# A change to a kernel

A Trainium2 kernel in Tile for eight cores. Each change is traced through the code before it is run; then its result is given, and at the end why.

## The inputs

From the reference program:

~~~python
kernel_name = 'mk_conv_attn_hybrid_d2_conv_nchw2048_r4_cdaf0f'
~~~

The reference program's inputs, by name, type and shape, before any split over the cores:

~~~text
x: bfloat16 [8, 512, 16, 16]
L0_conv_cfc_w: bfloat16 [512, 3]
L0_conv_bn_w: bfloat16 [512]
L0_conv_bn_b: bfloat16 [512]
L1_attn_w_q: bfloat16 [512, 512]
L1_attn_w_k: bfloat16 [512, 512]
L1_attn_w_v: bfloat16 [512, 512]
L1_attn_w_o: bfloat16 [512, 512]
L1_ffn_gate_w: bfloat16 [8, 512]
L1_ffn_wg: bfloat16 [8, 512, 256]
L1_ffn_wu: bfloat16 [8, 512, 256]
L1_ffn_wd: bfloat16 [8, 256, 512]
L1_ffn_sg: bfloat16 [512, 512]
L1_ffn_su: bfloat16 [512, 512]
L1_ffn_sd: bfloat16 [512, 512]
~~~

## The kernel

This version passes the check below.

~~~python
import numpy as np
import concourse.bass as bass
from concourse import mybir
F32 = mybir.dt.float32
BF16 = mybir.dt.bfloat16
ALU = mybir.AluOpType
ACT = mybir.ActivationFunctionType
AX = mybir.AxisListType
NT = 33
GRID = np.round(0.5 * np.sinh(np.linspace(-1, 1, NT + 1) * np.arcsinh(130.0)) * 64) / 64
SC = float(1.0 / np.sqrt(32.0) / 30.0)
BIG = 1e12
def input_shard_spec():
    return {"x": (("core_a", "core_b", "hbm"), None, None, None)}
def _const_table():
    w = np.diff(GRID)
    first = lambda a: np.concatenate([a[:1], np.diff(a), [0.0]])
    dT = np.concatenate([GRID[:1], np.diff(GRID)])
    dT[-1] = 0.0
    rows = np.concatenate([GRID, dT, first(NT / w)[: NT + 1], first(w / NT**3)[: NT + 1], np.arange(NT + 1)])
    rows = np.repeat(rows.reshape(1, -1), 128, 0)
    ph = np.repeat(np.array([[0.5, 0.5, 0.5, 0.5, -0.5]]), 128, 0)
    return np.concatenate([rows, ph], 1).astype(np.float32)
def kernel(tc, ins, outs):
    nc = tc.nc
    out = outs[0]
    tab = _const_table()
    NC_ = tab.shape[1]
    V, G, A, PE = nc.vector, nc.gpsimd, nc.scalar, nc.tensor
    with (
        tc.sbuf_pool(name="sb", bufs=1) as sb,
        tc.sbuf_pool(name="moe", bufs=4) as mp,
        tc.psum_pool(name="ps", bufs=1) as ps,
        tc.manual_schedule(
            engines={
                mybir.EngineType.PE,
                mybir.EngineType.Activation,
                mybir.EngineType.DVE,
                mybir.EngineType.Pool,
            }
        ),
    ):
        _cnt = [0]
        def T(shape, dt, name):
            return sb.tile(shape, dt, name=name)
        def PP(tag="a", bufs=4, dt=F32):
            _cnt[0] += 1
            n = 512 if dt == F32 else 1024
            return ps.tile([128, n], dt, name=f"p{tag}{_cnt[0]}", tag=tag, bufs=bufs)
        def GU(dt=F32):
            return PP("gu", 3, dt)
        xt = T([128, 4, 256], BF16, "xt")
        nc.sync.dma_start(out=xt[:], in_=ins["x"].rearrange("b (p k) h w -> p (b k) (h w)", k=4))
        ct = T([128, NC_], F32, "ct")
        nc.sync.dma_start(out=ct[:], in_=nc.inline_tensor(tab, name="ctab")[:, :])
        wnat = {}
        wna = [sb.tile([128, 2, 2048], BF16, name=f"wna{i}", tag=f"wn{i}") for i in range(2)]
        for n in ("q", "k", "v"):
            wnat[n] = wna["qkv".index(n) // 2][:, "qkv".index(n) % 2, :].rearrange("p (g i) -> p g i", g=4)
            nc.sync.dma_start(out=wnat[n], in_=ins["L1_attn_w_" + n].rearrange("(g p) i -> p g i", p=128))
        cw3 = T([128, 4, 3], BF16, "cw3")
        nc.sync.dma_start(out=cw3[:], in_=ins["L0_conv_cfc_w"].rearrange("(p k) j -> p k j", k=4))
        bnw = T([128, 4], BF16, "bnw")
        bnb = T([128, 4], BF16, "bnb")
        nc.sync.dma_start(out=bnw[:], in_=ins["L0_conv_bn_w"].rearrange("(p k) -> p k", k=4))
        nc.sync.dma_start(out=bnb[:], in_=ins["L0_conv_bn_b"].rearrange("(p k) -> p k", k=4))
        wnat["o"] = wna[1][:, 1, :].rearrange("p (g i) -> p g i", g=4)
        nc.sync.dma_start(out=wnat["o"], in_=ins["L1_attn_w_o"].rearrange("(p k) i -> p k i", k=4))
        gwn = T([8, 512], BF16, "gwn")
        nc.sync.dma_start(out=gwn[:], in_=ins["L1_ffn_gate_w"][:, :])
        sgu = {}
        for n in ("sg", "su"):
            sgu[n] = T([128, 4, 512], BF16, n)
            nc.sync.dma_start(out=sgu[n][:], in_=ins["L1_ffn_" + n].rearrange("(p k) i -> p k i", k=4))
        sd = T([128, 4, 512], BF16, "sd")
        nc.sync.dma_start(out=sd[:], in_=ins["L1_ffn_sd"].rearrange("(t p) h -> p t h", p=128))
        wg, wu, wd = [], [], []
        for e in range(8):
            wg.append(T([128, 4, 256], BF16, f"wg{e}"))
            wu.append(T([128, 4, 256], BF16, f"wu{e}"))
            wd.append(T([128, 2, 512], BF16, f"wd{e}"))
            nc.sync.dma_start(out=wg[e][:], in_=ins["L1_ffn_wg"][e].rearrange("(p k) i -> p k i", k=4))
            nc.sync.dma_start(out=wu[e][:], in_=ins["L1_ffn_wu"][e].rearrange("(p k) i -> p k i", k=4))
            nc.sync.dma_start(out=wd[e][:], in_=ins["L1_ffn_wd"][e].rearrange("(t p) h -> p t h", p=128))
        thr0, dT, dI, dW, iota = [ct[:, i * (NT + 1) : (i + 1) * (NT + 1)] for i in range(5)]
        pexp = ct[:, 5 * (NT + 1) : 5 * (NT + 1) + 5]
        mhalf = pexp[:, 4:5]
        warm = T([128, 1], F32, "warm")
        G.memset(warm[:], 0.0)
        A.activation(warm[:], warm[:], ACT.Tanh)
        onesb = T([128, 128], BF16, "onesb")
        G.memset(onesb[:], 1.0)
        identf = T([128, 128], F32, "identf")
        G.memset(identf[:], 1.0)
        G.affine_select(identf[:], identf[:], [[-1, 128]], ALU.is_equal, 0.0, base=0, channel_multiplier=1)
        ident = identf[:]
        bdt = T([128, 32, 4], F32, "bdt")
        G.memset(bdt[:], 1.0 / 4096.0)
        G.affine_select(bdt[:], bdt[:], [[-4, 32], [0, 4]], ALU.is_ge, 0.0, base=0, channel_multiplier=1)
        G.affine_select(bdt[:], bdt[:], [[4, 32], [0, 4]], ALU.is_ge, 0.0, base=3, channel_multiplier=-1)
        bd = bdt[:].rearrange("p a b -> p (a b)")
        identb = T([128, 128], BF16, "identb")
        G.tensor_copy(identb[:], ident)
        onesm = T([128, 128], BF16, "onesm")
        G.memset(onesm[:], 1.0 / 512.0)
        maskb = T([128, 128], BF16, "maskb")
        G.memset(maskb[:], 0.0)
        G.affine_select(maskb[:], maskb[:], [[-1, 128]], ALU.is_ge, -1e30, base=0, channel_multiplier=1)
        vaug = [T([128, 16, 33], BF16, f"va{i}") for i in range(2)]
        for i in range(2):
            G.memset(vaug[i][:, :, 32:33], 1.0)
        def dummy(n):
            d = PP("y", 1)
            for _ in range(n):
                PE.matmul(d[:, 0:128], lhsT=onesb[:], rhs=onesb[:], start=True, stop=True, skip_group_check=True)
        st = T([128, 2, 4], F32, "st")
        U01 = T([128, 2, 4], F32, "U01")
        U = T([128, 3, 4], F32, "U")
        junk = T([128, 256], BF16, "junk")
        for k in range(4):
            A.activation(junk[:], xt[:, k, :], ACT.Square, accum_out=st[:, 1, k : k + 1])
        V.tensor_reduce(out=st[:, 0, :], in_=xt[:], axis=AX.X, op=ALU.add)
        V.tensor_reduce(out=U01[:, 1, :], in_=xt[:], axis=AX.X, op=ALU.max)
        gst = PP()
        PE.matmul(gst[:, 0:8], lhsT=bd, rhs=st[:].rearrange("p a k -> p (a k)"), start=True, stop=True)
        pw = T([128, 5], F32, "pw")
        cv = T([128, 4], F32, "cv")
        V.scalar_tensor_tensor(cv[:], st[:, 0, :], -1.0 / 256.0, st[:, 0, :], ALU.mult, ALU.mult)
        V.tensor_scalar(U01[:, 0, :], st[:, 0, :], 1.0 / 256.0, None, ALU.mult)
        V.tensor_tensor(cv[:], st[:, 1, :], cv[:], ALU.add)
        gs = T([128, 2], F32, "gs")
        V.tensor_reduce(out=gs[:], in_=gst[:, 0:8].rearrange("p (a k) -> p a k", a=2), axis=AX.X, op=ALU.add)
        gm = gs[:, 0:1]
        ngm = T([128, 1], F32, "ngm")
        V.tensor_reduce(out=ngm[:], in_=gst[:, 0:4], axis=AX.X, op=ALU.add, negate=True)
        V.tensor_scalar(pw[:, 0:4], cv[:], 1.0 / 255.0, 0.0, ALU.mult, ALU.max)
        gv = T([128, 1], F32, "gv")
        V.scalar_tensor_tensor(gv[:], ngm[:], gm, gs[:, 1:2], ALU.mult, ALU.add)
        V.tensor_scalar(pw[:, 4:5], gv[:], 0.0, 1e-5, ALU.max, ALU.add)
        pr = T([128, 5], F32, "pr")
        G.tensor_tensor(pr[:], pw[:], pexp, ALU.pow)
        cstd = pr[:, 0:4]
        rstd = pr[:, 4:5]
        V.tensor_scalar(U[:, 0:2, :], U01[:], gm, rstd, ALU.subtract, ALU.mult)
        V.tensor_scalar(U[:, 2, :], cstd, rstd, None, ALU.mult)
        hr = T([128, 2], F32, "hr")
        G.tensor_scalar(hr[:, 0:1], rstd, 0.5, 0.0, ALU.mult, ALU.add)
        G.tensor_scalar(hr[:, 1:2], rstd, 0.5, 1.0, ALU.mult, ALU.add)
        cwb3 = T([128, 3, 4], F32, "cwb3")
        bns = T([128, 4], F32, "bns")
        G.tensor_scalar(bns[:], bnw[:], float(1.0 / np.sqrt(1.0 + 1e-5)), 0.0, ALU.mult, ALU.add)
        G.tensor_tensor(
            cwb3[:], cw3[:].rearrange("p k j -> p j k"), bns[:].unsqueeze(1).to_broadcast([128, 3, 4]), ALU.mult
        )
        gz = T([128, 4, 4], F32, "gz")
        G.tensor_copy(gz[:, 3, :], bnb[:])
        wT = {n: T([128, 4, 512], BF16, "wT" + n) for n in "qkv"}
        woT = T([128, 4, 512], BF16, "woT")
        wos = T([128, 4], F32, "wos")
        womb = T([128, 4], BF16, "womb")
        gateT = T([128, 4, 8], BF16, "gateT")
        def tr_qkv(n, kk):
            pt = GU(BF16)
            for k2 in range(2):
                for g in range(4):
                    PE.transpose(
                        pt[:, k2 * 512 + g * 128 : k2 * 512 + (g + 1) * 128],
                        wnat[n][:, g, kk * 2 + k2 :: 4],
                        identb[:],
                    )
            A.copy(wT[n][:, 2 * kk : 2 * kk + 2, :], pt[:])
        def tr_o(gg):
            pt = GU(BF16)
            for g2 in range(2):
                g = gg * 2 + g2
                for k in range(4):
                    PE.transpose(
                        pt[:, g2 * 512 + k * 128 : g2 * 512 + (k + 1) * 128],
                        wnat["o"][:, k, g * 128 : (g + 1) * 128],
                        identb[:],
                    )
            for g2 in range(2):
                g = gg * 2 + g2
                A.activation(
                    woT[:, g, :], pt[:, g2 * 512 : (g2 + 1) * 512], ACT.Identity, bias=wos[:, g : g + 1]
                )
        def tr_gate():
            pt = GU(BF16)
            for k in range(4):
                PE.transpose(pt[:, k * 8 : (k + 1) * 8], gwn[:, k::4], identb[0:8, 0:8])
            A.copy(gateT[:], pt[:, 0:32])
        def wo_mean():
            wp = PP()
            for g in range(4):
                for k in range(4):
                    PE.matmul(
                        wp[:, g : g + 1],
                        lhsT=wnat["o"][:, k, g * 128 : (g + 1) * 128],
                        rhs=onesm[:, 0:1],
                        start=k == 0,
                        stop=k == 3,
                    )
            A.activation(wos[:], wp[:, 0:4], ACT.Copy, scale=-1.0)
            A.copy(womb[:], wp[:, 0:4])
        tr_qkv("q", 0)
        tr_qkv("q", 1)
        tr_qkv("k", 0)
        fill = [
            [lambda: tr_qkv("k", 1)],
            [lambda: tr_qkv("v", 0)],
            [wo_mean, lambda: tr_qkv("v", 1)],
            [lambda: tr_o(0)],
        ]
        nd = [6, 8, 8, 2]
        Uf = U[:].rearrange("p j k -> p (j k)")
        v = Uf
        m = None
        for r in range(4):
            n0, n = (0, NT + 1) if r in (0, 3) else (1, NT)
            thr = (thr0 if r == 0 else iota)[:, n0 : n0 + n]
            cmpt = T([128, 12, n], BF16, f"cmpt{r}")
            V.tensor_tensor(
                cmpt[:],
                v.unsqueeze(2).to_broadcast([128, 12, n]),
                thr.unsqueeze(1).to_broadcast([128, 12, n]),
                ALU.is_le,
            )
            cnt = PP()
            for c in range(12):
                PE.matmul(cnt[:, 0:n], lhsT=onesb[:], rhs=cmpt[:, c, :], start=c == 0, stop=c == 11)
            for f in fill[r]:
                f()
            dummy(nd[r])
            mj = T([128, NT + 1], F32, f"mj{r}")
            vn = T([128, 12], F32, f"v{r}")
            if r == 0:
                ls = T([128, 3], F32, "ls")
                for i, tb in enumerate((dT, dI, dW)):
                    V.scalar_tensor_tensor(
                        mj[:], cnt[:, 0:n], 767.5, tb, ALU.is_lt, ALU.mult, accum_out=ls[:, i : i + 1]
                    )
                    if i == 1:
                        V.tensor_scalar(vn[:], v, ls[:, 0:1], ls[:, 1:2], ALU.subtract, ALU.mult)
                w3 = T([128, 1], F32, "w3")
                G.tensor_tensor(w3[:], ls[:, 2:3], ls[:, 2:3], ALU.mult)
                G.tensor_tensor(w3[:], w3[:], ls[:, 2:3], ALU.mult)
                cws = T([128, 3, 4], F32, "cws")
                G.tensor_scalar(cws[:], cwb3[:], w3[:], 0.0, ALU.mult, ALU.add)
                v = vn[:]
            else:
                m = T([128, 1], F32, f"m{r}")
                V.tensor_scalar(mj[:, 0:n], cnt[:, 0:n], 767.5, 0.0, ALU.is_lt, ALU.add, accum_out=m[:])
                if r < 3:
                    V.tensor_scalar(vn[:], v, m[:], float(NT), ALU.subtract, ALU.mult)
                    v = vn[:]
        ab = T([128, 2, 12], F32, "ab")
        V.tensor_scalar(ab[:, 0, :], v, m[:], -BIG, ALU.is_gt, ALU.mult)
        V.tensor_scalar(ab[:, 1, :], v, m[:], -BIG, ALU.is_le, ALU.mult)
        V.tensor_tensor(ab[:, 0, :], ab[:, 0, :], v, ALU.add)
        V.tensor_tensor(ab[:, 1, :], ab[:, 1, :], v, ALU.subtract)
        abm = T([128, 2], F32, "abm")
        V.tensor_reduce(out=abm[:], in_=ab[:], axis=AX.X, op=ALU.max)
        abp = PP()
        for i in range(2):
            PE.matmul(
                abp[:, i * 128 : (i + 1) * 128],
                lhsT=abm[:, i : i + 1].to_broadcast([128, 128]),
                rhs=ident,
                start=True,
                stop=True,
            )
        tr_o(1)
        tr_gate()
        dummy(26)
        sel = T([128, 1], F32, "sel")
        mk = T([128, NT + 1], F32, "mk")
        V.tensor_scalar(mk[:], cnt[:, 0 : NT + 1], 768.0, 0.0, ALU.is_equal, ALU.add, accum_out=sel[:])
        V.tensor_scalar(sel[:], sel[:], 1.0, -0.5, ALU.min, ALU.mult)
        AB = T([128, 2], F32, "AB")
        V.tensor_reduce(out=AB[:], in_=abp[:, 0:256].rearrange("p (a t) -> p a t", a=2), axis=AX.X, op=ALU.max)
        dab = T([128, 1], F32, "dab")
        V.tensor_scalar(dab[:], AB[:, 0:1], AB[:, 1:2], sel[:], ALU.add, ALU.mult)
        d1 = T([128, 3, 4], F32, "d1")
        V.tensor_scalar(d1[:], v.rearrange("p (j k) -> p j k", j=3), AB[:, 0:1], dab[:], ALU.subtract, ALU.subtract)
        d2 = T([128, 3, 4], F32, "d2")
        de = T([128, 3, 4], F32, "de")
        V.tensor_tensor(de[:], d1[:], cws[:], ALU.mult)
        V.tensor_tensor(d2[:], d1[:], d1[:], ALU.mult)
        V.tensor_tensor(gz[:, 0:3, :], d2[:], de[:], ALU.mult)
        z = T([128, 4], F32, "z")
        V.tensor_reduce(out=z[:], in_=gz[:].rearrange("p j k -> p k j"), axis=AX.X, op=ALU.add)
        th = T([128, 4], F32, "th")
        A.activation(th[:], z[:], ACT.Tanh, scale=0.5)
        avb = T([128, 2, 4], F32, "avb")
        av, bv = avb[:, 0, :], avb[:, 1, :]
        V.tensor_scalar(av, th[:], hr[:, 0:1], hr[:, 1:2], ALU.mult, ALU.add)
        V.tensor_scalar(bv, av, 1.0, ngm[:], ALU.subtract, ALU.mult)
        avh = T([128, 2, 4], BF16, "avh")
        V.tensor_scalar(avh[:], avb[:], 1.0 / 512.0, None, ALU.mult)
        t1f = [T([128, 4, 128], F32, f"t1f{i}") for i in range(2)]
        c1f = [T([128, 4, 128], F32, f"c1f{i}") for i in range(2)]
        msb = [T([128, 128], F32, f"msb{i}") for i in range(2)]
        cb1 = [[T([128, 2, 128], BF16, f"c1b{i}{h}") for h in range(2)] for i in range(2)]
        Ms = {}
        def t1_part(i, k, eng):
            sl = slice(i * 128, (i + 1) * 128)
            if eng == "V":
                V.tensor_scalar(
                    t1f[i][:, k, :], xt[:, k, sl], avb[:, 0, k : k + 1], avb[:, 1, k : k + 1], ALU.mult, ALU.add
                )
            else:
                A.activation(
                    t1f[i][:, k, :], xt[:, k, sl], ACT.Identity, scale=avb[:, 0, k : k + 1], bias=avb[:, 1, k : k + 1]
                )
        def mean1(i, tag, bufs):
            sl = slice(i * 128, (i + 1) * 128)
            M = PP(tag, bufs)
            Ms[i] = M
            for k in range(4):
                PE.matmul(
                    M[:, 0:128],
                    lhsT=avh[:, 0, k : k + 1].to_broadcast([128, 128]),
                    rhs=xt[:, k, sl],
                    start=k == 0,
                    stop=False,
                )
            for k in range(4):
                PE.matmul(
                    M[:, 0:128],
                    lhsT=avh[:, 1, k : k + 1].to_broadcast([128, 128]),
                    rhs=onesb[:],
                    start=False,
                    stop=k == 3,
                )
        def center1(i, h):
            V.tensor_tensor(
                cb1[i][h][:],
                t1f[i][:, 2 * h : 2 * h + 2, :],
                Ms[i][:, 0:128].unsqueeze(1).to_broadcast([128, 2, 128]),
                ALU.subtract,
            )
        def c1res(i):
            G.tensor_tensor(c1f[i][:], t1f[i][:], msb[i][:].unsqueeze(1).to_broadcast([128, 4, 128]), ALU.subtract)
        def dm(t, n):
            for _ in range(n):
                PE.matmul(t[:, 384:512], lhsT=onesb[:], rhs=onesb[:], start=True, stop=True, skip_group_check=True)
        sq1 = [T([128, 4, 128], BF16, f"sq1{i}") for i in range(2)]
        sq2 = [T([128, 4, 128], BF16, f"sq2{i}") for i in range(2)]
        rcs, rps, vps = {}, {}, {}
        def var_mm(key, sq, tag="a", bufs=4):
            vp = PP(tag, bufs)
            vps[key] = vp
            for k in range(4):
                PE.matmul(vp[:, 0:1], lhsT=sq[:, k, :], rhs=onesm[:, 0:1], start=k == 0, stop=k == 3)
        def var_pow(key):
            ve = T([128, 1], F32, f"ve{key}")
            V.tensor_scalar(ve[:], vps[key][:, 0:1], 1e-5, None, ALU.add)
            rc = T([128, 1], F32, f"rc{key}")
            G.tensor_tensor(rc[:], ve[:], mhalf, ALU.pow)
            rcs[key] = rc
        def row_mm(key, tag="a", bufs=4):
            rp = PP(tag, bufs)
            PE.matmul(rp[:, 0:128], lhsT=rcs[key][:].to_broadcast([128, 128]), rhs=ident, start=True, stop=True)
            rps[key] = rp
        qT = [T([128, 4, 128], BF16, f"qT{i}") for i in range(2)]
        kT = [T([128, 4, 128], BF16, f"kT{i}") for i in range(2)]
        rr = [T([128, 128], F32, f"rr{i}") for i in range(2)]
        pj = {}
        def proj(i, n, tag="a", bufs=4):
            pp = PP(tag, bufs)
            pj[n, i] = pp
            c = lambda k: cb1[i][k // 2][:, k % 2, :]
            if n == "v":
                for k in range(4):
                    PE.matmul(pp[:], lhsT=c(k), rhs=wT["v"][:, k, :], start=k == 0, stop=k == 3)
                return
            for k in range(4):
                for g in range(4):
                    PE.matmul(
                        pp[:, g * 128 : (g + 1) * 128],
                        lhsT=wT[n][:, k, g * 128 : (g + 1) * 128],
                        rhs=c(k),
                        start=k == 0 and g == 0,
                        stop=k == 3,
                        skip_group_check=True,
                    )
        def evac(i, n):
            if n == "v":
                A.activation(
                    vaug[i][:, :, 0:32], pj[n, i][:].rearrange("p (h d) -> p h d", h=16), ACT.Copy, scale=rcs[1, i][:]
                )
            else:
                V.tensor_tensor(
                    (qT if n == "q" else kT)[i][:],
                    pj[n, i][:].rearrange("p (g t) -> p g t", g=4),
                    rr[i][:].unsqueeze(1).to_broadcast([128, 4, 128]),
                    ALU.mult,
                )
        mx = [T([128, i + 1, 16], F32, f"mx{i}") for i in range(2)]
        tt = [sb.tile([128, i + 1, 16, 128], F32, name=f"tt{i}") for i in range(2)]
        tm = [T([128, 16], BF16, f"tm{i}") for i in range(2)]
        P = [T([128, i + 1, 16, 128], BF16, f"P{i}") for i in range(2)]
        bk = {}
        def st_mask(i, jj, tag="a", bufs=4):
            bk["st", i, i, jj] = PP(tag, bufs)
            PE.matmul(
                bk["st", i, i, jj][:],
                lhsT=identb[:],
                rhs=maskb[:].unsqueeze(1).to_broadcast([128, 4, 128]),
                start=True,
                stop=False,
                skip_group_check=True,
            )
        def st_mm(i, j, jjs, tag="a", bufs=4):
            for jj in jjs:
                if ("st", i, j, jj) not in bk:
                    bk["st", i, j, jj] = PP(tag, bufs)
            for g in range(4):
                for jj in jjs:
                    PE.matmul(
                        bk["st", i, j, jj][:, g * 128 : (g + 1) * 128],
                        lhsT=qT[i][32 * jj : 32 * jj + 32, g, :],
                        rhs=kT[j][32 * jj : 32 * jj + 32, g, :],
                        start=j != i,
                        stop=True,
                        skip_group_check=True,
                    )
        def st_max(i, j, jj):
            V.tensor_reduce(
                out=mx[i][:, j, 4 * jj : 4 * jj + 4],
                in_=bk["st", i, j, jj][:].rearrange("p (g t) -> p g t", g=4),
                axis=AX.X,
                op=ALU.max,
            )
        def ts_mm(i, j, jjs, tags):
            for jj, (tag, bufs) in zip(jjs, tags):
                bk["ts", i, j, jj] = PP(tag, bufs)
            for g in range(4):
                for jj in jjs:
                    PE.matmul(
                        bk["ts", i, j, jj][:, g * 128 : (g + 1) * 128],
                        lhsT=kT[j][32 * jj : 32 * jj + 32, g, :],
                        rhs=qT[i][32 * jj : 32 * jj + 32, g, :],
                        start=True,
                        stop=True,
                        skip_group_check=True,
                    )
        def ts_tanh(i, j, jj):
            A.activation(
                tt[i][:, j, 4 * jj : 4 * jj + 4, :],
                bk["ts", i, j, jj][:].rearrange("p (g t) -> p g t", g=4),
                ACT.Tanh,
                scale=SC,
            )
        def tmax(i, jjs):
            sl = slice(4 * jjs[0], 4 * jjs[-1] + 4)
            if i == 1:
                V.tensor_tensor(mx[1][:, 0, sl], mx[1][:, 0, sl], mx[1][:, 1, sl], ALU.max)
            A.activation(tm[i][:, sl], mx[i][:, 0, sl], ACT.Tanh, scale=SC)
        def bc_mm(i, jj):
            bc = PP()
            bk["bc", i, jj] = bc
            for g in range(4):
                PE.matmul(
                    bc[:, g * 128 : (g + 1) * 128],
                    lhsT=tm[i][:, 4 * jj + g : 4 * jj + g + 1].to_broadcast([128, 128]),
                    rhs=identb[:],
                    start=True,
                    stop=True,
                )
        def sub(i, jj):
            sl = tt[i][:, :, 4 * jj : 4 * jj + 4, :]
            V.tensor_tensor(
                sl,
                sl,
                bk["bc", i, jj][:].rearrange("p (g t) -> p g t", g=4).unsqueeze(1).to_broadcast([128, i + 1, 4, 128]),
                ALU.subtract,
            )
        def expo(i, jj):
            A.activation(
                P[i][:, :, 4 * jj : 4 * jj + 4, :], tt[i][:, :, 4 * jj : 4 * jj + 4, :], ACT.Exp, scale=30.0
            )
            dl = P[i][:, i, 4 * jj : 4 * jj + 4, :]
            G.affine_select(dl, dl, [[0, 4], [1, 128]], ALU.is_ge, 0.0, base=0, channel_multiplier=-1)
        an = [T([128, 4, 4, 32], BF16, f"an{i}") for i in range(2)]
        aT = [T([128, 4, 128], BF16, f"aT{i}") for i in range(2)]
        rs = [T([128, 16], F32, f"rs{i}") for i in range(2)]
        c2f = [T([128, 4, 128], F32, f"c2f{i}") for i in range(2)]
        tl = [T([128, 4, 128], BF16, f"tl{i}") for i in range(2)]
        def pv(i, b):
            O = PP()
            bk["O", i, b] = O
            O3 = O[:, 0:264].rearrange("p (h d) -> p h d", h=8)
            for h8 in range(8):
                hp = b * 8 + h8
                h = 4 * (hp % 4) + hp // 4
                for j in range(i + 1):
                    PE.matmul(O3[:, h8, :], lhsT=P[i][:, j, hp, :], rhs=vaug[j][:, h, :], start=j == 0, stop=j == i)
        def norm(i, b):
            O = bk["O", i, b]
            V.reciprocal(rs[i][:, 8 * b : 8 * b + 8], O[:, 0:264].rearrange("p (h d) -> p h d", h=8)[:, :, 32])
            V.tensor_tensor(
                an[i][:].rearrange("p g jj d -> p jj g d")[:, 2 * b : 2 * b + 2, :, :],
                O[:, 0:264].rearrange("p (jj g d) -> p jj g d", jj=2, g=4)[:, :, :, 0:32],
                rs[i][:, 8 * b : 8 * b + 8]
                .rearrange("p (jj g) -> p jj g", jj=2)
                .unsqueeze(3)
                .to_broadcast([128, 2, 4, 32]),
                ALU.mult,
            )
        def tra(i):
            pt = PP(dt=BF16)
            for g in range(4):
                PE.transpose(pt[:, g * 128 : (g + 1) * 128], an[i][:, g, :, :].rearrange("p jj d -> p (jj d)"), identb[:])
            A.copy(aT[i][:], pt[:, 0:512])
        def wo_mm(i):
            W = PP()
            bk["W", i] = W
            for k in range(4):
                for g in range(4):
                    PE.matmul(
                        W[:, k * 128 : (k + 1) * 128],
                        lhsT=woT[:, g, k * 128 : (k + 1) * 128],
                        rhs=aT[i][:, g, :],
                        start=g == 0,
                        stop=g == 3,
                    )
        def wr_mm(i):
            wr = PP()
            bk["wr", i] = wr
            for g in range(4):
                PE.matmul(
                    wr[:, 0:128],
                    lhsT=womb[:, g : g + 1].to_broadcast([128, 128]),
                    rhs=aT[i][:, g, :],
                    start=g == 0,
                    stop=g == 3,
                )
        def center2(i, h):
            sl = slice(2 * h, 2 * h + 2)
            V.tensor_tensor(
                c2f[i][:, sl, :],
                bk["W", i][:, h * 256 : (h + 1) * 256].rearrange("p (k t) -> p k t", k=2),
                c1f[i][:, sl, :],
                ALU.add,
            )
            A.activation(sq2[i][:, sl, :], c2f[i][:, sl, :], ACT.Square)
        def scale2(i, h):
            sl = slice(2 * h, 2 * h + 2)
            V.tensor_tensor(
                tl[i][:, sl, :],
                c2f[i][:, sl, :],
                rps[2, i][:, 0:128].unsqueeze(1).to_broadcast([128, 2, 128]),
                ALU.mult,
            )
        c2b = [T([128, 4, 128], BF16, f"c2b{i}") for i in range(2)]
        c2l = [T([128, 4, 128], BF16, f"c2l{i}") for i in range(2)]
        cw = [T([128, 8], BF16, f"cw{i}") for i in range(2)]
        cwb = [T([128, 8, 128], BF16, f"cwb{i}") for i in range(2)]
        x2 = [T([128, 4, 128], F32, f"x2{i}") for i in range(2)]
        mr = [T([128, 128], F32, f"mr{i}") for i in range(2)]
        def split2(i):
            A.copy(c2b[i][:], c2f[i][:])
            G.tensor_tensor(c2l[i][:], c2f[i][:], c2b[i][:], ALU.subtract)
        def logits_mm(i):
            lgp = PP()
            bk["lg", i] = lgp
            for n, t in enumerate((c2b[i], c2l[i])):
                for k in range(4):
                    PE.matmul(
                        lgp[:, 0:8], lhsT=t[:, k, :], rhs=gateT[:, k, :], start=n + k == 0, stop=n == 1 and k == 3
                    )
        rt = {}
        def route_a(i):
            l = T([128, 8], F32, f"lg{i}")
            V.tensor_scalar(l[:], bk["lg", i][:, 0:8], rcs[2, i][:], None, ALU.mult)
            m8 = T([128, 8], F32, f"m8{i}")
            V.max(out=m8[:], in_=l[:])
            nm = T([128, 1], F32, f"nm{i}")
            V.tensor_scalar(nm[:], m8[:, 0:1], -1.0, None, ALU.mult)
            ex = T([128, 8], F32, f"ex{i}")
            A.activation(ex[:], l[:], ACT.Exp, bias=nm[:])
            rt[i] = (l, m8, ex)
        def route_b(i):
            l, m8, ex = rt[i]
            em = T([128, 8], F32, f"em{i}")
            es = T([128, 1], F32, f"es{i}")
            V.scalar_tensor_tensor(em[:], l[:], m8[:, 1:2], ex[:], ALU.is_ge, ALU.mult, accum_out=es[:])
            er = T([128, 1], F32, f"er{i}")
            V.reciprocal(er[:], es[:])
            V.tensor_scalar(cw[i][:], em[:], er[:], 0.5, ALU.mult, ALU.mult)
        def cwb_mm(i, h):
            cp = PP()
            for e in range(4):
                PE.matmul(
                    cp[:, e * 128 : (e + 1) * 128],
                    lhsT=cw[i][:, 4 * h + e : 4 * h + e + 1].to_broadcast([128, 128]),
                    rhs=identb[:],
                    start=True,
                    stop=True,
                )
            A.copy(cwb[i][:, 4 * h : 4 * h + 4, :], cp[:])
        def resid1(i):
            V.tensor_tensor(mr[i][:], bk["wr", i][:, 0:128], msb[i][:], ALU.add)
        def resid2(i):
            G.tensor_tensor(x2[i][:], c2f[i][:], mr[i][:].unsqueeze(1).to_broadcast([128, 4, 128]), ALU.add)
        mine0 = T([128, 4, 128], BF16, "mine0")
        mine1 = [T([128, 128], BF16, f"mine1{k}") for k in range(4)]
        every0 = sb.tile([128, 8, 512], BF16, name="every0", tag="wn0")
        every1t = sb.tile([128, 4, 8, 128], BF16, name="every1", tag="wn1")
        every1 = [every1t[:, k, :, :] for k in range(4)]
        GW = [
            (
                lambda k, it, s=s: sgu["sg"][:, k, (2 * s + it) * 128 : (2 * s + it + 1) * 128],
                lambda k, it, s=s: sgu["su"][:, k, (2 * s + it) * 128 : (2 * s + it + 1) * 128],
                lambda it, k, s=s: sd[:, 2 * s + it, k::4],
                None,
            )
            for s in range(2)
        ] + [
            (
                lambda k, it, e=e: wg[e][:, k, it * 128 : (it + 1) * 128],
                lambda k, it, e=e: wu[e][:, k, it * 128 : (it + 1) * 128],
                lambda it, k, e=e: wd[e][:, it, k::4],
                e,
            )
            for e in range(8)
        ]
        gus, hs = {}, {}
        def up(i, e):
            gw, uw, _, _ = GW[e]
            gu = GU()
            gus[i, e] = gu
            for half, w in enumerate((gw, uw)):
                for it in range(2):
                    for k in range(4):
                        PE.matmul(
                            gu[:, (half * 2 + it) * 128 : (half * 2 + it + 1) * 128],
                            lhsT=w(k, it),
                            rhs=tl[i][:, k, :],
                            start=k == 0,
                            stop=k == 3,
                        )
        aas = {}
        def act_a(i, e):
            gu = gus[i, e]
            th_ = mp.tile([128, 256], BF16, name="th_", bufs=3)
            A.activation(th_[:], gu[:, 0:256], ACT.Tanh, scale=0.5)
            a_ = mp.tile([128, 256], BF16, name="a_", bufs=3)
            V.scalar_tensor_tensor(a_[:], th_[:], 1.0, gu[:, 0:256], ALU.add, ALU.mult)
            aas[i, e] = a_
        def act_b(i, e):
            gu = gus[i, e]
            a_ = aas[i, e]
            ce = GW[e][3]
            h_ = mp.tile([128, 2, 128], BF16, name="h_", bufs=11)
            if ce is None:
                V.scalar_tensor_tensor(h_[:], a_[:], 0.5, gu[:, 256:512], ALU.mult, ALU.mult)
            else:
                b_ = mp.tile([128, 2, 128], BF16, name="b_", bufs=3)
                if i == 0 and 2 <= e <= 4:
                    u_ = mp.tile([128, 256], BF16, name="u_", bufs=2)
                    A.copy(u_[:], gu[:, 256:512])
                    G.tensor_tensor(b_[:], a_[:], u_[:], ALU.mult)
                else:
                    V.tensor_tensor(b_[:], a_[:], gu[:, 256:512], ALU.mult)
                G.tensor_tensor(h_[:], b_[:], cwb[i][:, ce, :].unsqueeze(1).to_broadcast([128, 2, 128]), ALU.mult)
            hs[i, e] = h_
        def send0():
            with tc.collective(replica_groups=[list(range(8))], shared_outs=[every0[:]], sems=1) as cc:
                (recv,) = cc.sems
                cc.remote_dma_broadcast_einops(
                    every0[:], mine0[:].rearrange("p k t -> p (k t)"), remote_sem=recv, repeat="R p f -> S p R f"
                )
                cc.wait_inc(recv, 16, acquire=[every0[:]])
            ov = out.rearrange("r (p k) h w -> p r k (h w)", k=4)
            for k in range(4):
                nc.sync.dma_start(out=ov[:, :, k, 0:128], in_=every0[:, :, k * 128 : (k + 1) * 128])
        E_ = mybir.EngineType
        Y4 = [("y", 1), ("gu", 3), ("gu", 3), ("gu", 3)]
        t1_part(0, 0, "V")
        t1_part(0, 1, "A")
        t1_part(0, 2, "V")
        t1_part(0, 3, "A")
        mean1(0, "a", 4)
        center1(0, 0)
        center1(0, 1)
        for h in range(2):
            A.activation(sq1[0][:, 2 * h : 2 * h + 2, :], cb1[0][h][:], ACT.Square)
        A.copy(msb[0][:], Ms[0][:, 0:128])
        proj(0, "q")
        var_mm((1, 0), sq1[0])
        mean1(1, "y", 1)
        proj(0, "k")
        for k in range(4):
            t1_part(1, k, "V" if k < 2 else "A")
        var_pow((1, 0))
        center1(1, 0)
        center1(1, 1)
        row_mm((1, 0))
        A.copy(rr[0][:], rps[1, 0][:, 0:128])
        A.copy(msb[1][:], Ms[1][:, 0:128])
        for h in range(2):
            A.activation(sq1[1][:, 2 * h : 2 * h + 2, :], cb1[1][h][:], ACT.Square)
        proj(0, "v", "gu", 3)
        var_mm((1, 1), sq1[1], "gu", 3)
        evac(0, "q")
        evac(0, "k")
        for jj in range(4):
            st_mask(0, jj)
        evac(0, "v")
        c1res(0)
        st_mm(0, 0, range(4))
        ts_mm(0, 0, range(4), [("gu", 3)] * 3 + [("y", 1)])
        var_pow((1, 1))
        for jj in range(4):
            st_max(0, 0, jj)
            ts_tanh(0, 0, jj)
            tmax(0, [jj])
        proj(1, "q", "gu", 3)
        bc_mm(0, 0)
        bc_mm(0, 1)
        bc_mm(0, 2)
        row_mm((1, 1), "y", 1)
        sub(0, 0)
        expo(0, 0)
        bc_mm(0, 3)
        sub(0, 1)
        A.copy(rr[1][:], rps[1, 1][:, 0:128])
        expo(0, 1)
        proj(1, "k", "gu", 3)
        sub(0, 2)
        expo(0, 2)
        sub(0, 3)
        expo(0, 3)
        evac(1, "q")
        pv(0, 0)
        dm(bk["st", 0, 0, 0], 6)
        norm(0, 0)
        pv(0, 1)
        norm(0, 1)
        proj(1, "v", "gu", 3)
        tra(0)
        evac(1, "k")
        evac(1, "v")
        for jj in (0, 1):
            st_mm(1, 0, [jj])
        wo_mm(0)
        st_max(1, 0, 0)
        ts_mm(1, 0, range(4), Y4)
        dm(bk["O", 0, 1], 8)
        center2(0, 0)
        center2(0, 1)
        ts_tanh(1, 0, 0)
        st_max(1, 0, 1)
        var_mm((2, 0), sq2[0])
        st_mm(1, 0, [2, 3])
        dm(bk["O", 0, 1], 8)
        var_pow((2, 0))
        ts_tanh(1, 0, 1)
        ts_tanh(1, 0, 2)
        st_max(1, 0, 2)
        st_max(1, 0, 3)
        split2(0)
        ts_tanh(1, 0, 3)
        row_mm((2, 0))
        scale2(0, 0)
        scale2(0, 1)
        wr_mm(0)
        resid1(0)
        st_mask(1, 0)
        st_mask(1, 1)
        c1res(1)
        Y = PP("y", 1)
        def down0(e):
            for it in range(2):
                for k in range(4):
                    PE.matmul(
                        Y[:, k * 128 : (k + 1) * 128],
                        lhsT=GW[e][2](it, k),
                        rhs=hs[0, e][:, it, :],
                        start=e == 0 and it == 0 and k == 0,
                        stop=False,
                        skip_group_check=True,
                    )
        def sub2(jj):
            bc_mm(1, jj)
            sub(1, jj)
        L = lambda f, *a: (lambda: f(*a))
        A2 = [("a", 4)] * 4
        A2 = [("a", 4)] * 4
        mid = {
            0: [
                L(st_mm, 1, 1, [0, 1]),
                L(ts_mm, 1, 1, [0, 1], A2),
                L(st_max, 1, 1, 0),
                L(st_max, 1, 1, 1),
                L(ts_tanh, 1, 1, 0),
                L(ts_tanh, 1, 1, 1),
                L(st_mask, 1, 2),
                L(st_mask, 1, 3),
            ],
            1: [
                L(st_mm, 1, 1, [2, 3]),
                L(tmax, 1, [0, 1]),
                L(ts_mm, 1, 1, [2, 3], A2),
                L(st_max, 1, 1, 2),
                L(ts_tanh, 1, 1, 2),
                L(st_max, 1, 1, 3),
                L(ts_tanh, 1, 1, 3),
                L(logits_mm, 0),
            ],
            2: [L(sub2, 0), L(route_a, 0), L(tmax, 1, [2, 3])],
            3: [L(sub2, 1), L(cwb_mm, 0, 0), L(cwb_mm, 0, 1)],
            4: [L(sub2, 2), L(sub2, 3)],
            7: [L(norm, 1, 1)],
        }
        end = {
            2: [L(expo, 1, 0), L(route_b, 0)],
            3: [L(expo, 1, 1), L(down0, 0)],
            4: [L(expo, 1, 2), L(expo, 1, 3), L(down0, 1)],
            5: [L(resid2, 0), L(down0, 2), L(pv, 1, 0), L(norm, 1, 0)],
            6: [L(down0, 3), L(pv, 1, 1)],
            7: [L(down0, 4)],
            8: [L(tra, 1), L(down0, 5), L(wo_mm, 1), L(center2, 1, 0), L(center2, 1, 1)],
            9: [
                L(var_mm, (2, 1), sq2[1]),
                L(var_pow, (2, 1)),
                L(down0, 6),
                L(wr_mm, 1),
                L(resid1, 1),
                L(down0, 7),
            ],
            10: [
                L(split2, 1),
                L(row_mm, (2, 1)),
                L(scale2, 1, 0),
                L(scale2, 1, 1),
                L(down0, 8),
                L(down0, 9),
            ],
        }
        for s_ in range(11):
            if s_ < 10:
                up(0, s_)
            if 1 <= s_ <= 10:
                act_a(0, s_ - 1)
            for f in mid.get(s_, []):
                f()
            if 1 <= s_ <= 10:
                act_b(0, s_ - 1)
            for f in end.get(s_, []):
                f()
        V.tensor_tensor(mine0[:], Y[:].rearrange("p (k t) -> p k t", k=4), x2[0][:], ALU.add)
        tail1 = {
            1: [L(logits_mm, 1), L(route_a, 1)],
            2: [L(route_b, 1)],
            5: [L(resid2, 1)],
        }
        send0()
        for s_ in range(11):
            if s_ < 10:
                up(1, s_)
            if s_ >= 1:
                act_a(1, s_ - 1)
                if s_ == 3:
                    cwb_mm(1, 0)
                    cwb_mm(1, 1)
                act_b(1, s_ - 1)
            for f in tail1.get(s_, []):
                f()
        Yk = [PP("y", 1) if k == 0 else PP() for k in range(4)]
        def down1(k, es):
            for e in es:
                for it in range(2):
                    PE.matmul(
                        Yk[k][:, 0:128],
                        lhsT=GW[e][2](it, k),
                        rhs=hs[1, e][:, it, :],
                        start=e == 0 and it == 0,
                        stop=e == 9 and it == 1,
                        skip_group_check=True,
                    )
        def fin(k):
            V.tensor_tensor(mine1[k][:], Yk[k][:, 0:128], x2[1][:, k, :], ALU.add)
        down1(0, range(9))
        down1(1, range(5))
        down1(0, [9])
        fin(0)
        down1(1, range(5, 10))
        fin(1)
        down1(2, range(10))
        fin(2)
        down1(3, range(10))
        fin(3)
        ov = out.rearrange("r (p k) h w -> p r k (h w)", k=4)
        with tc.collective(replica_groups=[list(range(8))], shared_outs=[every1t[:]], sems=4) as cc:
            for k in range(4):
                cc.remote_dma_broadcast_einops(
                    every1[k], mine1[k][:], remote_sem=cc.sems[k], repeat="R p f -> S p R f"
                )
            for k in range(4):
                cc.wait_inc(cc.sems[k], 16, acquire=[every1[k]])
        for k in range(4):
            (nc.sync, nc.scalar)[k % 2].dma_start(out=ov[:, :, k, 128:256], in_=every1[k])
~~~

## The check

Each version is built for the chip and then run in the instruction-level simulator with its race detector on. The run must end, and the outputs must be finite and agree with the reference within bounds. A version can fail by a data race, a semaphore race, a deadlock, NaN or inf, wrong values, a read of memory that it has not written, or a refusal by the build. The simulator fills memory that was never written with NaN and refuses most reads of bytes that still belong to an earlier tile. Tile gives a tile its slot at its first write; tiles of one tag take their slots in the order in which the code first writes them, while other ready work may be reordered; a deadlock over slots is found when the kernel is built.

## Change 1, to the kernel above

~~~diff
--- before.py
+++ after.py
@@ -1,6 +1,7 @@
 import numpy as np
 import concourse.bass as bass
 from concourse import mybir
+from concourse.replica_groups import PhysicalAddress, get_dma_mask_from_physical, logical_to_physical_core_id
 F32 = mybir.dt.float32
 BF16 = mybir.dt.bfloat16
 ALU = mybir.AluOpType
@@ -895,11 +896,28 @@
         fin(3)
         ov = out.rearrange("r (p k) h w -> p r k (h w)", k=4)
         with tc.collective(replica_groups=[list(range(8))], shared_outs=[every1t[:]], sems=4) as cc:
-            for k in range(4):
-                cc.remote_dma_broadcast_einops(
-                    every1[k], mine1[k][:], remote_sem=cc.sems[k], repeat="R p f -> S p R f"
-                )
-            for k in range(4):
-                cc.wait_inc(cc.sems[k], 16, acquire=[every1[k]])
+            for arm in tc.SwitchCoreId([E_.Pool], n=256):
+                rank = arm.logical % 8
+                home = logical_to_physical_core_id(arm.logical - rank, arm.node_id_4)
+                dst = PhysicalAddress.from_phys(home, node_id=arm.node_id_4)
+                mask = get_dma_mask_from_physical(arm.pa.phys, home)
+                for k in range(4):
+                    cc.remote_dma(
+                        every1[k][:, rank, :],
+                        mine1[k][:],
+                        remote_sem=cc.sems[k],
+                        pid=dst.pnc,
+                        routing_id=dst.rid,
+                        dma_engine_mask=mask,
+                    )
+                if rank == 0:
+                    for k in range(4):
+                        inc = sum(
+                            get_dma_mask_from_physical(
+                                logical_to_physical_core_id(arm.logical + q, arm.node_id_4), home
+                            ).bit_count()
+                            for q in range(8)
+                        )
+                        cc.wait_inc(cc.sems[k], inc, acquire=[every1[k]])
         for k in range(4):
             (nc.sync, nc.scalar)[k % 2].dma_start(out=ov[:, :, k, 128:256], in_=every1[k])
~~~

### Trace

1. The diff, hunk by hunk.
 - Import hunk: adds `PhysicalAddress`, `get_dma_mask_from_physical` and `logical_to_physical_core_id`. No buffer is touched.
 - Send hunk: four `remote_dma_broadcast_einops` calls become a `tc.SwitchCoreId([E_.Pool], n=256)` with four `cc.remote_dma` calls per arm. Touched: `mine1[k]` as source, `every1[k][:, rank, :]` as destination, `cc.sems[k]`, and the engine mask.
 - Wait hunk: `cc.wait_inc(cc.sems[k], 16, ...)` on every core becomes a wait with a computed `inc`, under `if rank == 0:`.
 - Unchanged after it: the four output DMAs reading `every1[k]`. No pool tag, PSUM bank or tile shape is altered.

2. Names. `E_ = mybir.EngineType` is set well before the collective, and `E_.Pool` is among the engines of `tc.manual_schedule`. The imported functions lie outside the printed code, as do the attributes `arm.logical`, `arm.node_id_4` and `arm.pa.phys`. Whether the builder accepts them cannot be decided from the printed lines, and no fault is charged to them.

3. Where does each core send? `rank = arm.logical % 8` and `home = logical_to_physical_core_id(arm.logical - rank, ...)`.
 - Logical 0: rank 0, home from 0.
 - Logical 3: rank 3, home from 3 - 3 = 0.
 - Logical 7: rank 7, home from 0.
 - Logical 11, should such an arm run: rank 3, home from 8.
 So within the group `list(range(8))`, every sender addresses the same core, logical 0. `pid=dst.pnc, routing_id=dst.rid` come from that `home`. No line names any other destination.

4. Shapes of the send. `every1[k]` is `every1t[:, k, :, :]`, that is [128, 8, 128] BF16. `every1[k][:, rank, :]` is [128, 128], and `mine1[k]` is [128, 128] BF16. On core 0, for k = 0, the eight senders fill columns `[:, 0, :]` through `[:, 7, :]`, each 256 bytes per partition and disjoint. For k = 3 the same holds in the last quarter. Both ends are SBUF, and partitions come from dim 0 on both sides. Core 0 therefore receives 4 x 8 x 256 = 8192 bytes per partition, which is the whole of `every1t`. The index `rank` matches the R position of the replaced broadcast, and the output view uses it as r. Core 0's placement is sound.

5. Does the wait on core 0 count correctly? For rank 0, `arm.logical + q` for q = 0..7 runs over all senders, and `inc` is the sum of `.bit_count()` of each sender's mask towards `home`. Sender q uses `get_dma_mask_from_physical(arm.pa.phys, home)` with its own physical id, so the terms pair up if `arm.pa.phys` and `logical_to_physical_core_id` agree, which the printed code cannot show. The Trainium skill, in DMA: Bandwidth & Descriptors, says a completion semaphore counts one strongly ordered +1 per participating engine, and that only the full count means the data landed. Waiting for the full sum over eight senders meets that: no sender's share can be missing when the sum is reached. The four semaphores are separate, one per k, so k = 1 completions cannot fill k = 0's count. Several senders share a semaphore, but the only wait on it asks for the total. No semaphore race is found here.

6. Can the wait hang? Core 0's sends are issued by its own Pool arm before its waits, and the printed lines show no wait in the arms of the other seven. No cycle appears in the printed lines. How the collective handles its ready signals is not printed.

7. What happens on cores 1 to 7? For rank 3 the arm issues four sends into core 0's SBUF and stops, since `if rank == 0:` is false. Who writes `every1t` on core 3? Its slices are named as a destination only in `cc.remote_dma`, and by step 3 each such write lands on core 0. Core 0 does not send back. So on cores 1 to 7 no byte of `every1t` is written.

8. Is it read there? The last loop lies outside both the arm and the `if`: `(nc.sync, nc.scalar)[k % 2].dma_start(out=ov[:, :, k, 128:256], in_=every1[k])`. All eight cores run it. On core 3, k = 0 goes on sync, k = 1 on scalar, k = 2 on sync and k = 3 on scalar. Each reads [128, 8, 128] of `every1t`, none of it written on that core.

9. What do those bytes hold? `every1t` is made with `tag="wn1"` in a pool of `bufs=1`, the slot of `wna[1]`, which is `[128, 2, 2048]` BF16: 2 x 2048 x 2 = 8192 bytes per partition. `every1t` takes 4 x 8 x 128 x 2 = 8192. They overlap entirely. `wna[1]` was filled by the DMAs of `wnat["v"]` (half 0) and `wnat["o"]` (half 1). On cores 1 to 7 these bytes thus still come from an earlier tile, the kind of read the simulator refuses. If ownership alone were moved by the `shared_outs` declaration, the values would be old weights or fill, not the result.

10. Could something close this? `shared_outs=[every1t[:]]` declares the destination but moves no data, and `acquire=[every1[k]]` runs only in the rank 0 arm. `send0` writes `every0`, tag `wn0`, not this slot. The output DMA has no rank condition. Nothing printed closes it. One thing could soften it: a check that looks only at core 0's `out` and treats the declared destination as written. The printed code does not show which cores' outputs are compared. `input_shard_spec` shards only `x`, and every core writes a full `out`.

11. Remaining places. `mine1[k]` is written by `fin(k)` before its send and by nothing later. The earlier `send0` collective and its wait of 16 are untouched. The output DMAs on core 0 come behind the acquired waits.

12. Weighing. Core 0's gather is consistent in index and count. On the other seven cores the output DMAs read a tile whose slot was last written as `wna[1]`, on every schedule. The forecast is a refused read of another tile's data; wrong values would come next if ownership were not tracked there. A builder refusal of the one-sided wait is possible but not supported by the printed lines.

Verdict before the run: it reads memory that it has not written, or goes out of bounds (chance of passing: 20 in 100).

### Result

The version read memory that it had not written, or went out of bounds.

~~~text
concourse.bass_interp.WorkerFailure: Worker process crashed during simulation: 2 (exit code 1), 3 (exit code 1), 4 (exit code 1), 6 (exit code 1), 7 (exit code 1), 8 (exit code 1)
Worker 2 raised RuntimeError: Attempt to read data for sbuf tensor every1_585 (id: 157) accessed memory that's potentially conflicting with
- wna1_110 (line 58, id: 9)
(The other workers' errors are in this exception's `raised`, and on stderr.)
~~~

## Trying a fix

Steps 7 to 9 found this fault: worker 2's read of `every1_585` meets bytes still held by `wna1_110`, their shared slot being tag `wn1`. Every core needs all eight slices and its own counts; guarding the output would leave `out[..., 128:256]` unwritten on seven cores.

~~~diff
--- before.py
+++ after.py
@@ -899,25 +899,22 @@
             for arm in tc.SwitchCoreId([E_.Pool], n=256):
                 rank = arm.logical % 8
-                home = logical_to_physical_core_id(arm.logical - rank, arm.node_id_4)
-                dst = PhysicalAddress.from_phys(home, node_id=arm.node_id_4)
-                mask = get_dma_mask_from_physical(arm.pa.phys, home)
+                homes = [
+                    logical_to_physical_core_id(arm.logical - rank + q, arm.node_id_4) for q in range(8)
+                ]
                 for k in range(4):
-                    cc.remote_dma(
-                        every1[k][:, rank, :],
-                        mine1[k][:],
-                        remote_sem=cc.sems[k],
-                        pid=dst.pnc,
-                        routing_id=dst.rid,
-                        dma_engine_mask=mask,
-                    )
-                if rank == 0:
-                    for k in range(4):
-                        inc = sum(
-                            get_dma_mask_from_physical(
-                                logical_to_physical_core_id(arm.logical + q, arm.node_id_4), home
-                            ).bit_count()
-                            for q in range(8)
+                    for home in homes:
+                        dst = PhysicalAddress.from_phys(home, node_id=arm.node_id_4)
+                        mask = get_dma_mask_from_physical(arm.pa.phys, home)
+                        cc.remote_dma(
+                            every1[k][:, rank, :],
+                            mine1[k][:],
+                            remote_sem=cc.sems[k],
+                            pid=dst.pnc,
+                            routing_id=dst.rid,
+                            dma_engine_mask=mask,
                         )
-                        cc.wait_inc(cc.sems[k], inc, acquire=[every1[k]])
+                inc = sum(get_dma_mask_from_physical(h, homes[rank]).bit_count() for h in homes)
+                for k in range(4):
+                    cc.wait_inc(cc.sems[k], inc, acquire=[every1[k]])
         for k in range(4):
             (nc.sync, nc.scalar)[k % 2].dma_start(out=ov[:, :, k, 128:256], in_=every1[k])
~~~

Each core now receives eight disjoint slices for every k, and each arm announces the sum of the mask sizes of its eight senders, so the output reads after the join wait for the landed data. New risks are 32 sends in each of up to 256 arms, masks for pairs of cores not used before, and per-arm totals that must equal the increments. The index and count arithmetic pair up, so a pass is more likely than not. Chance of passing: 73 in 100.

The patched version passed the check.

The run confirms that sends to all eight `homes`, with a count announced in every arm, cure the fault in the simulator; the patched version was not run on a chip. Given up is the gather on one home core. "Every core needs all eight slices" holds only if every core's `out` must be complete, which neither the run nor the printed code shows. The mask sums passed only as part of the whole patch.

## Why change 1 failed

A core's shared buffer holds its peers' data only if some send reaches that core, and a `wait_inc` in one arm brings none: the join pads the other arms' lower counts up to the largest, so the last loop's wait passes there with nothing landed. Before the change the broadcast pushed into all eight cores, and each waited for 16 with `acquire=[every1[k]]`. The changed code on a chip (not run) would store old weights there.

The trace in hindsight. Steps 7 and 8 decided it, and step 9's slot arithmetic holds. Steps 6 and 10 speak of the waits as run by core 0's arm, which is false: `wait_inc` executes nothing by default. It makes later uses of `every1[k]` wait for the count, and the join pads that count on the other cores. The first result settles step 10's doubt about ownership: declaring `shared_outs` did not make the declared destination count as written. It settles step 2's doubt too, since the version was built and simulated, so the unseen helper names were accepted. Step 5 rested on left-out mask helpers and step 6 on unprinted ready signals. The patched version uses the same helpers for every pair of cores in the group and passed, which supports step 5's pairing of counts and step 6's finding of no hang in the simulator. Whether the check compares the other cores' `out` stays open. No second fault was named.

To carry over. When a broadcast into every core's buffer becomes sends to one home core, find every later read of that buffer and check that it runs only where the data lands; a wait declared in one arm does not show that the other cores received anything.
